# A change to a kernel

A Trainium2 kernel in raw Bass. Each change is traced through the code before it is run; then its result is given, and at the end why.

## The inputs

From the reference program:

~~~python
kernel_name = 'mk_xattn_ffn_d4_seqx_r4_d07c09'
~~~

The reference program's inputs, by name, type and shape:

~~~text
x: float32 [8, 256, 512]
ctx_1024: float32 [8, 256, 256]
fside_BxSx2_0: float32 [8, 256, 2]
mask_BxS2_bf1: bool [8, 256]
L0_xattn_Wq: float32 [512, 2048]
L0_xattn_Wk: float32 [256, 1024]
L0_xattn_Wv: float32 [256, 1024]
L0_xattn_Wo: float32 [2048, 512]
L0_ffn_router_logits: float32 [512, 8]
L0_ffn_gating_einsum: float32 [8, 2, 512, 512]
L0_ffn_linear: float32 [8, 512, 512]
L0_ffn_per_expert_scale: float32 [8]
L0_ffn_router_scale: float32 [512]
L1_xattn_Wq: float32 [512, 512]
L1_xattn_bq: float32 [512]
L1_xattn_Wk: float32 [256, 512]
L1_xattn_bk: float32 [512]
L1_xattn_Wv: float32 [256, 512]
L1_xattn_bv: float32 [512]
L1_xattn_Wkv_dca: float32 [256, 1024]
L1_xattn_bkv_dca: float32 [1024]
L1_xattn_qn_w: float32 [32]
L1_xattn_qn_b: float32 [32]
L1_xattn_kn_w: float32 [32]
L1_xattn_kn_b: float32 [32]
L1_xattn_kn_dca_w: float32 [32]
L1_xattn_kn_dca_b: float32 [32]
L1_xattn_Wo: float32 [512, 512]
L1_xattn_bo: float32 [512]
L1_ffn_W_up: float32 [2048, 512]
L1_ffn_W_gate: float32 [2048, 512]
L1_ffn_W_down: float32 [512, 2048]
L2_xattn_Wq: float32 [512, 512]
L2_xattn_Wkv: float32 [256, 1024]
L2_xattn_Wout: float32 [512, 512]
L2_xattn_bout: float32 [512]
L2_ffn_factors: float32 [8, 512, 512]
L2_ffn_bias: float32 [512]
L3_xattn_Wq: float32 [512, 2048]
L3_xattn_Wk: float32 [256, 2048]
L3_xattn_Wv: float32 [256, 2048]
L3_xattn_Wo: float32 [2048, 512]
L3_xattn_gq: float32 [128]
L3_xattn_gk: float32 [128]
L3_ffn_router_w: float32 [512, 16]
L3_ffn_router_b: float32 [16]
L3_ffn_expert_w: float32 [512, 512]
L3_ffn_expert_b: float32 [512]
~~~

## The kernel

This version passes the check below. Parts that the changes do not touch are left out, as marked.

~~~python
import concourse.bass as bass
from concourse import mybir
from concourse.alu_op_type import AluOpType as ALU
import numpy as np
ACT = mybir.ActivationFunctionType
AX = mybir.AxisListType
F32 = mybir.dt.float32
F32R = mybir.dt.float32r
BF16 = mybir.dt.bfloat16
I32 = mybir.dt.int32
U32 = mybir.dt.uint32
U8 = mybir.dt.uint8
NB, S, D, C = 8, 256, 512, 256
T = NB * S
NT = T // 128
# ... lines 16 to 19 left out
ONE = {
    "erh": 1, "eexp": 2, "cos": 3, "sin": 4, "mfh": 5, "crh": 6, "cwh": 7, "cexp": 9,
    "elt": 1, "ecount": 2, "etab": 3, "ewt": 4, "vdp": 5, "tsum": 6, "clt": 7, "cgate": 8,
    "ones": 1, "anym": 2, "mrow": 3, "onesb": 4, "erl": 5, "erlo": 6, "evar": 7, "edl": 8, "oa": 9, "first": 10, "eplace": 11, "eob": 12, "eoh": 13, "tokens": 15, "known": 16, "eow": 17, "vdd": 18, "gqk": 19, "crl": 20, "cwl": 21, "cprob": 23, "ccc": 24,
    "iota": 1, "ers": 2, "tri": 4, "places": 5, "eot": 6, "ready1": 7, "ready2": 8, "mfl": 9,
    "mask": 16, "rl_in": 48, "n_wd": 64, "n_pos": 80, "gqk_in": 128, "cw": 144,
# ... lines 26 to 29 left out
CHOICE_ON = {"ctl": "gelu", "ctp": "hh", "cta": "down"}
CTX_ON = {"ctx2": "vd0"}
# ... lines 32 to 43 stand in the diff
    def count_on(self, table):
        for name, n in table.items():
            self.base["s_" + name] = n
    def wait_ge(self, sem, value):
        if value > 0:
            value += self.base.get(sem.name, 0)
        if value > self.passed.get(sem.name, 0):
            self.passed[sem.name] = value
            self.e.wait_ge(sem, value)
    def act(self, out, in_, func, **kw):
        return self.e.activation(out, in_, func, **kw)
    def acopy(self, out, in_, **kw):
        return self.e.activation(out, in_, ACT.Copy, **kw)
    def copy(self, out, in_):
        return self.e.tensor_copy(out, in_)
    def tt(self, out, a, b, op):
        return self.e.tensor_tensor(out, a, b, op)
    def ts(self, out, a, s1, s2, op0, op1=None):
        if s2 is None:
            return self.e.tensor_scalar(out, a, s1, None, op0)
        return self.e.tensor_scalar(out, a, s1, s2, op0, op1)
# ... lines 65 to 68 left out
    def dma(self, out, in_):
        return self.e.dma_start(out, in_)
    def mm(self, out, l, r, start=True, stop=True, skip=False):
        return self.e.matmul(out, l, r, start=start, stop=stop, skip_group_check=skip)
    def mms(self, out, terms, start=True, stop=True, skip=False):
        n = len(terms)
        for i, (l, r) in enumerate(terms):
            m = self.mm(out, l, r, start and i == 0, stop and i == n - 1, skip)
        return m
# ... lines 78 to 81 left out
        self[name] = self.nc.alloc_semaphore("s_" + name)
        return self[name]
# ... lines 84 to 90 stand in the diff
def ln_rs(n, t):
    return ln_var(n, t) + (16 if n else t + 1)
def ln_xl(n, t):
    return 16 * LN_SPLIT[n] + t + 1
def ln_at(n, t):
    return 16 * n + t + 1
def stat_at(n, t):
    return 16 * (n - (n > 2)) + t + 1
class Program:
    def __init__(self, nc, ins, out):
        self.nc, self.ins, self.out = nc, ins, out
        self.names = 0
        self.S = Sems(nc)
        for name, first in (CHOICE_ON | CTX_ON | STACKS_ON).items():
            self.S[name] = self.S[first]
        self.W = {}
        self.psum = nc.alloc_psum_tensor("banks", [128, 8, 512], F32)
        self.banks = [self.psum[:, i, :] for i in range(8)]
# ... lines 109 to 112 left out
        self.XH = self.sb("XH", [128, 4, T], F32R)
        self.xl_at = self.top
        self.XL = self.sb("XL", [128, 4, T], F32R)
# ... lines 116 to 120 left out
        self.mv = self.sb("mv", [128, NT, 2], F32)
        self.rs = self.sb("rs", [128, NT], F32)
        self.st = self.sb("st", [128, NT, 6], F32)
        self.xn_at = self.top
        self.xn = self.sb("xn", [128, 2, D], F32)
# ... lines 126 to 129 left out
        self.XS = nc.dram_tensor("rows_in", (T, D), F32, kind="Internal").ap()
# ... lines 131 to 135 left out
    def at(self, name, shape, dt, offset):
        self.names += 1
        return self.nc.alloc_sbuf_tensor_at(f"{name}_{self.names}", shape, dt, offset=offset)
    def sb(self, name, shape, dt):
        t = self.at(name, shape, dt, self.top)
        self.top += wsize(shape, dt)
        assert self.top <= END, (name, self.top - END)
        return t
# ... lines 144 to 152 left out
        S = self.S
# ... lines 154 to 169 left out
    def pool_start(self, pool):
        S = self.S
        pool.e.memset(self.ident[:], 0.0).then_inc(S["const"], 1)
        pool.wait_ge(S["const"], 1)
        pool.e.affine_select(out=self.ident[:], in_=self.ident[:], compare_op=ALU.not_equal, fill=1.0,
                             base=0, pattern=[[-1, 128]], channel_multiplier=1).then_inc(S["const"], 1)
        pool.e.memset(self.mhalf[:], -0.5).then_inc(S["const"], 1)
    def dve_start(self, dve):
        S = self.S
# ... lines 179 to 187 left out
    def dve_stat(self, dve, n, t):
        S = self.S
        dve.e.bn_stats(self.st[:, t, :], self.X[:, t, :]).then_inc(S["bn"], 1)
        dve.wait_ge(S["bn"], stat_at(n, t))
        dve.e.bn_aggr(self.mv[:, t, :], self.st[:, t, :]).then_inc(S["stat"], 1)
# ... lines 193 to 195 left out
        S = self.S
# ... lines 197 to 199 left out
        S = self.S
# ... lines 201 to 208 left out
    def dve_ln_low(self, dve, n, t):
        S = self.S
        tok = slice(128 * t, 128 * t + 128)
# ... lines 212 to 214 left out
    def dve_ln(self, dve, n, t, keep=None):
        for k in self.ln_asked(n, t):
            self.dve_ln_var(dve, n, k)
        for k in ([0, 1] if t == 0 else [t + 1] if t + 1 < NT else []) if n else []:
            self.dve_ln_norm(dve, n, k, keep)
        if n in LN_SPLIT:
            self.dve_ln_low(dve, n, t)
# ... lines 222 to 224 left out
    def pool_ln(self, pool, n, t):
        S = self.S
        if n in LN_EACH:
            for k in self.ln_asked(n, t):
                pool.wait_ge(S["var"], ln_var(n, k))
                self.rsqrt(pool, self.rs[:, k:k + 1], self.sc1[:, k:k + 1]).then_inc(S["rs"], 1)
                if n == 0:
                    pool.wait_ge(S["rs"], ln_rs(0, k) - 1)
                    pool.ts(self.W[0]["nm"][:, k:k + 1], self.mv[:, k, 0:1], self.rs[:, k:k + 1], -1.0, ALU.mult, ALU.mult
                            ).then_inc(S["rs"], 1)
        elif t == 0:
            pool.wait_ge(S["var"], ln_var(n, 0))
            self.rsqrt(pool, self.rs[:], self.sc1[:]).then_inc(S["rs"], 1)
    def pe_ln(self, pe, n, t, keep=None):
        S = self.S
        xn, z = self.ln_out(t, keep), self.banks[t % 2]
        if t >= 2:
            if n in LN_SPLIT:
                pe.wait_ge(S["xl"], ln_xl(n, t - 2))
            else:
                pe.wait_ge(S["xh"], ln_at(n, t - 2))
        pe.wait_ge(S["xn"], ln_at(n, t))
        for k in range(4):
            m = self.turn(pe, z[:, 128 * k:128 * k + 128], xn[:, 128 * k:128 * k + 128])
        m.then_inc(S["ln_turned"], 1)
    def act_ln(self, act, n, t):
        S = self.S
        for k in ([0, 1] if t == 0 else [t + 1] if t + 1 < NT else []) if n == 0 else []:
            act.wait_ge(S["ln_turned"], k - 1)
            act.wait_ge(S["rs"], ln_rs(0, k))
            act.act(self.xn[:, k % 2, :], self.X[:, k, :], ACT.Identity, bias=self.W[0]["nm"][:, k:k + 1], scale=self.rs[:, k:k + 1]
                    ).then_inc(S["xn"], 1)
        tok = slice(128 * t, 128 * t + 128)
# ... lines 258 to 264 stand in the diff
        self.dve_stat(dve, n, t)
        self.dve_ln_var(dve, n, t)
    def pool_late(self, pool, n, t):
        S = self.S
# ... lines 269 to 277 stand in the diff
        if t >= 2:
            pe.wait_ge(S["xl"], ln_xl(n, t - 2))
        pe.wait_ge(S["xn"], ln_at(n, t))
        for k in range(4):
            m = self.turn(pe, z[:, 128 * k:128 * k + 128], self.xn[:, t % 2, 128 * k:128 * k + 128])
        m.then_inc(S["ln_turned"], 1)
    def act_late(self, act, n, t):
        S, tok = self.S, slice(128 * t, 128 * t + 128)
        act.wait_ge(S["ln_turned"], ln_at(n, t))
        act.acopy(self.XH[:, :, tok], self.banks[4 + t % 2][:].rearrange("p (c n) -> p c n", c=4)).then_inc(S["xh"], 1)
    def dve_late_low(self, dve, n, t):
        S, tok = self.S, slice(128 * t, 128 * t + 128)
        dve.wait_ge(S["xh"], ln_at(n, t))
        dve.tt(self.XL[:, :, tok], self.banks[4 + t % 2][:].rearrange("p (c n) -> p c n", c=4), self.XH[:, :, tok].bitcast(F32),
               ALU.subtract).then_inc(S["xl"], 1)
    def wait_xt(self, e, n, t):
        if n in LN_SPLIT:
            e.wait_ge(self.S["xl"], ln_xl(n, t))
        else:
            e.wait_ge(self.S["xh"], ln_at(n, t))
    def wide_steps(self, L):
        l0 = L == 0
# ... lines 300 to 361 left out
        if L in self.LATE:
            yield "logits", 2
    def wide_tiles(self, L):
        l0 = L == 0
# ... lines 366 to 370 left out
        def sb(name, shape, dt):
            self.place[L][name] = self.top
            w[name] = self.sb(name, shape, dt)
# ... lines 374 to 404 left out
        for n in ("mx", "nb", "sm", "rc"):
            sb(n, [128, 2, 4], F32)
        if l0:
# ... lines 408 to 410 left out
            sb("nm", [128, NT], F32)
# ... lines 412 to 417 stand in the diff
            sb("K1", [128, 4, 128], F32)
# ... lines 419 to 421 left out
        self.W[L] = w
# ... lines 423 to 430 left out
    def side_done(self, e, n):
        S, kind = self.S, self.side_load(n)[0]
        if kind == "part":
            e.wait_ge(S["n_lok"], n - 47)
# ... lines 435 to 441 left out
        S, w = self.S, self.W[0]
# ... lines 443 to 455 left out
        S, w = self.S, self.W[0]
# ... lines 457 to 465 left out
        S, w = self.S, self.W[0]
# ... lines 467 to 486 left out
        S, w, l0 = self.S, self.W[L], L == 0
# ... lines 488 to 503 left out
    def act_part(self, act, L, u):
        S, w = self.S, self.W[L]
# ... lines 506 to 511 left out
        act.acopy(w["woh"][:, j, :, :], w["wor"][:]).then_inc(S["woh"], 1)
    def dve_part(self, dve, L, u):
        S, w = self.S, self.W[L]
# ... lines 515 to 519 left out
    def act_partkv(self, act, u):
        S, w = self.S, self.W[3]
        act.wait_ge(S["wkv0"], 128 + 32 * (u + 1))
        act.wait_ge(S["vz"], 8 * u)
        act.acopy(w["kvh"][:], w["kvr"][:]).then_inc(S["kvh"], 1)
    def pool_partkv(self, pool, u):
        S, w = self.S, self.W[3]
        pool.wait_ge(S["kvh"], u + 1)
        pool.tt(w["kvl"][:], w["kvr"][:], w["kvh"][:].bitcast(F32), ALU.subtract).then_inc(S["kvl"], 1)
    def act_ctx(self, act, u):
        S, w, b = self.S, self.W[3], u % 8
        act.wait_ge(S["vz"], u)
        act.acopy(w["CH"][:], self.CTX[:, :, 256 * b:256 * b + 256]).then_inc(S["ch"], 1)
    def pool_ctx(self, pool, u):
        S, w, b = self.S, self.W[3], u % 8
        pool.wait_ge(S["ch"], u + 1)
        pool.tt(w["CL"][:], self.CTX[:, :, 256 * b:256 * b + 256], w["CH"][:].bitcast(F32), ALU.subtract).then_inc(S["cl"], 1)
    def sp_wide(self, sp, L):
        S, w, l0 = self.S, self.W[L], L == 0
# ... lines 539 to 541 left out
        for step, g in self.wide_steps(L):
            if step == "side":
# ... lines 544 to 549 stand in the diff
            sp.wait_ge(S["fsum"], 64)
            for i in range(2):
                sp.wait_ge(S[f"xs{i}"], 32 * 48)
        for name, n in [("wq", 8), ("wo", 8)]:
            sp.wait_ge(S[name], 16 * n * (1 if l0 else 2))
# ... lines 555 to 561 stand in the diff
        S, w, l0 = self.S, self.W[L], L == 0
        n = 0 if l0 else 6
        for step, u in self.wide_steps(L):
            if step == "side":
                self.pool_side(pool, u)
            if step == "ln":
                self.pool_ln(pool, n, u)
# ... lines 569 to 589 left out
    def pe_wide(self, pe, L):
        S, w, l0, banks = self.S, self.W[L], L == 0, self.banks
# ... lines 592 to 595 left out
        for step, u in self.wide_steps(L):
# ... lines 597 to 607 left out
            if step == "proj":
                g, b = u // 8, u % 8
                j = g % 2
                tok = slice(256 * b, 256 * b + 256)
# ... lines 612 to 639 left out
                for h in range(2):
                    cs = slice(128 * h, 128 * h + 128)
                    terms = []
                    for c in range(4):
                        xh, xl = self.XH[:, c, tok], self.XL[:, c, tok]
# ... lines 645 to 679 left out
            if step == "scores":
                b = u % 8
                for qt in range(2):
# ... lines 683 to 695 left out
                    for h in range(2):
                        qh, ql = (w[x][:, h, 128 * qt:128 * qt + 128] for x in ("QH", "QL"))
# ... lines 698 to 700 left out
            if step == "pv":
# ... lines 702 to 706 left out
                if l0:
                    terms = []
# ... lines 709 to 713 left out
                for h in range(0 if l0 else 2):
                    vs = slice(128 * h, 128 * h + 128)
                    terms = []
# ... lines 717 to 722 left out
            if step == "out":
# ... lines 724 to 726 left out
                ts = slice(128 * i, 128 * i + 128)
# ... lines 728 to 731 left out
                terms = []
                for h in range(2):
                    oh, ol, wh, wl = w["OH"][:, h, ts], w["OL"][:, h, ts], w["woh"][:, j, h, :], w["wol"][:, j, h, :]
                    terms += [(oh, wh), (oh, wl), (ol, wh)]
                pe.mms(z[:], terms).then_inc(S["y"], 1)
# ... lines 737 to 743 stand in the diff
        U0 = 0 if l0 else 64
# ... lines 745 to 749 left out
        for step, u in self.wide_steps(L):
# ... lines 751 to 763 left out
            if step == "proj":
                if not l0:
                    act.wait_ge(S["kz"], u + 1)
                    act.wait_ge(S["exp"], 4 * U)
                    act.act(banks[3][:], banks[1][:], ACT.Square).then_inc(S["ksq"], 1)
                if l0:
# ... lines 770 to 774 left out
                    act.acopy(w["VH"][:, u % 2, :, :], k[:, 256:512].rearrange("p (t n) -> p t n", t=2)).then_inc(S["vh"], 1)
# ... lines 776 to 786 left out
            if step == "late":
# ... lines 788 to 791 left out
                act.acopy(w["KH"][:], kk, scale=w["gqk"][:, 0:1]).then_inc(S["kh"], 1)
            if step == "scores":
                j = u % 2
                for qt in range(2):
# ... lines 796 to 799 left out
                    for h in range(2):
                        i = 2 * qt + h
                        act.act(w["P"][:, qt, h, :], z[:, 256 * h:256 * h + 256], ACT.Exp, bias=w["nb"][:, j, i:i + 1],
                                scale=SC if l0 else w["qst"][:, 1, i:i + 1], accum_out=w["sm"][:, j, i:i + 1]).then_inc(S["exp"], 1)
                if l0 and u < 63:
                    c = 256 * ((u + 1) % 8)
                    for qt in range(2):
                        act.wait_ge(S["exp"], 4 * U + 2 * qt + 2)
                        act.acopy(banks[2 + qt][:].rearrange("p (h n) -> p h n", h=2),
                                  w["mrow"][:, c:c + 256].unsqueeze(1).to_broadcast([128, 2, 256])).then_inc(S["seed"], 1)
            if step == "turn":
                for qt in range(2):
                    act.wait_ge(S["pt"], 2 * U + qt + 1)
                    act.wait_ge(S["ov"], U)
                    act.acopy(w["PH"][:, qt, :, :, :].rearrange("p k h n -> p (k h n)"), banks[4 + qt][:]).then_inc(S["ph"], 1)
            if step == "pvout":
                act.wait_ge(S["ov"], U + 1)
                act.wait_ge(S["y"], 2 * U)
                act.acopy(w["OH"][:], banks[6][:].rearrange("p (h n) -> p h n", h=2)).then_inc(S["oh"], 1)
# ... lines 819 to 825 stand in the diff
        dve.red(w["anym"][:], w["mu8"][:].rearrange("p (b s) -> p b s", b=NB), ALU.max).then_inc(S["dve_one"], 1)
        dve.ts(w["mrow"][:], w["mu8"][:], 1.0, 1e30, ALU.subtract, ALU.mult).then_inc(S["dve_one"], 1)
        dve.e.memset(w["onesb"][:], 1.0).then_inc(S["dve_one"], 1)
    def dve_wide(self, dve, L):
        S, w, l0, banks = self.S, self.W[L], L == 0, self.banks
# ... lines 831 to 835 left out
        if not l0:
            dve.wait_ge(S["load_a"], ONE["gqk_in"])
            dve.tt(w["gqk"][:], w["gq"][:, 0:1], w["gq"][:, 1:2], ALU.mult).then_inc(S["dve_one"], 1)
        for step, u in self.wide_steps(L):
# ... lines 840 to 850 left out
            if step == "proj":
                j, k = u % 2, banks[1]
                if l0:
                    dve.wait_ge(S["vh"], u + 1)
                    dve.tt(w["KL"][:, 0, :], k[:, 0:256], w["KH"][:, 0, :].bitcast(F32), ALU.subtract).then_inc(S["k0"], 1)
# ... lines 856 to 899 left out
            if step == "norm":
                j, b = u % 2, u % 8
                dve.wait_ge(S["exp"], 4 * U + 4)
                dve.e.reciprocal(w["rc"][:, j, :], w["sm"][:, j, :]).then_inc(S["n"], 1)
# ... lines 904 to 919 left out
            if step == "out":
# ... lines 921 to 923 left out
                dve.wait_ge(S["xadd"], 2 * (U - 8) + i + 1 if v >= 8 else 0)
# ... lines 925 to 946 stand in the diff
            yield "wup", j
# ... lines 948 to 957 left out
        for j in range(NBLK):
# ... lines 959 to 985 left out
            if 15 <= j < 23:
# ... lines 987 to 996 stand in the diff
            place[:] = at, end
        def sb(name, shape, dt):
            w[name] = self.at("e" + name, shape, dt, place[0])
            place[0] += wsize(shape, dt)
            assert place[0] <= place[1], name
        stand(base + 90112, END)
        sb("tok", [128, 40], I32)
# ... lines 1004 to 1007 left out
        w["end"] = place[0]
# ... lines 1009 to 1018 stand in the diff
        sb("i8", [128, NT, 8], U32)
# ... lines 1020 to 1025 left out
        sb("sm", [128, 12, NT], F32)
# ... lines 1027 to 1032 left out
        sb("pi", [128, 3, 2 * NT], I32)
        sb("pb", [128, 2, 2 * NT], F32)
# ... lines 1035 to 1041 stand in the diff
        stand(self.xh_at, self.xl_at)
        sb("xs", [128, 3, 512], F32)
        for n in ("xh", "xl", "hh", "hl"):
# ... lines 1045 to 1047 left out
        sb("os", [128, 2, 512], F32)
        self.W["e"] = w
# ... lines 1050 to 1062 stand in the diff
                    sp.wait_ge(S["dve_one"], ONE["first"])
# ... lines 1064 to 1084 left out
        sp.wait_ge(S["load_b"], ONE["esc"])
    def pool_experts(self, pool):
# ... lines 1087 to 1095 stand in the diff
        pool.e.memset(w["tri"][:], 1.0).then_inc(S["pool_one"], 1)
        pool.wait_ge(S["pool_one"], ONE["tri"] - 1)
        pool.e.affine_select(out=w["tri"][:], in_=w["tri"][:], compare_op=ALU.is_gt, fill=0.0, base=0,
                             pattern=[[1, 128]], channel_multiplier=-1).then_inc(S["pool_one"], 1)
        pool.e.iota(w["io"][:], [[1, 128]], base=0, channel_multiplier=0, allow_small_or_imprecise_dtypes=True)
        pool.e.iota(w["tid"][:], [[T, 2], [128, NT]], base=1, channel_multiplier=1, allow_small_or_imprecise_dtypes=True
                    ).then_inc(S["pool_one"], 1)
        pool.wait_ge(S["dve_one"], ONE["eob"])
# ... lines 1104 to 1110 stand in the diff
                pool.e.indirect_dma_start(w["xs"][:, j % 3, :], None, self.XS, bass.IndirectOffsetOnAxis(w["tok"][:, j:j + 1], 0)
                                          ).then_inc(S[f"rows{j % 3}"], 16)
# ... lines 1113 to 1118 left out
                self.pool_center(pool, j)
            if step == "key1" and j[0] in ("k", "dk"):
# ... lines 1121 to 1143 stand in the diff
        m.then_inc(S["pe_one"], 1)
        z, oa = banks[2], w["OA"][:].rearrange("p t e -> p (t e)")
# ... lines 1146 to 1155 left out
        for step, j in self.block_steps():
# ... lines 1157 to 1168 left out
            if step == "upper":
# ... lines 1170 to 1176 left out
                for half in range(2):
                    z = banks[2 + half]
                    pe.wait_ge(S["gelu"] if half == 0 else S["hh"], j)
                    for c in range(4):
                        xh, xl = (w[x][:, j % 2, c, :] for x in ("xh", "xl"))
# ... lines 1182 to 1213 left out
                m.then_inc(S["down"], 1)
# ... lines 1215 to 1231 stand in the diff
            if step == "turn":
                act.wait_ge(S["xs_turned"], j + 1)
                act.wait_ge(S["up"], 2 * (j - 1))
                act.acopy(w["xh"][:, j % 2, :, :].rearrange("p c n -> p (c n)"), banks[j % 2][:]).then_inc(S["n_ek"], 1)
# ... lines 1236 to 1239 left out
            if step == "mid":
                act.wait_ge(S["hh_turned"], j + 1)
                act.wait_ge(S["down"], j - 1)
                act.acopy(w["hh"][:, j % 2, :, :].rearrange("p c n -> p (c n)"), banks[4 + j % 2][:]).then_inc(S["n_eq"], 1)
            if step == "key0" and j[0] in ("k", "dk"):
                self.act_key(act, *j[:2])
    def dve_experts(self, dve):
# ... lines 1247 to 1270 stand in the diff
        for t in range(NT):
# ... lines 1272 to 1275 left out
        dve.tt(sm[:, 3, :], m8[:, :, 1], m8[:, :, 0], ALU.subtract).then_inc(S["dve_one"], 1)
        dve.wait_ge(S["act_one"], ONE["eexp"])
        b = rt(dve.ts(sm[:, 5, :], sm[:, 4, :], 1.0, None, ALU.add))
# ... lines 1279 to 1339 left out
        rt(dve.e.tensor_scalar(pi[:, 1, :], pi[:, 0, :], 127, None, ALU.bitwise_and))
# ... lines 1341 to 1347 stand in the diff
        dve.tt(w["OB"][:], w["jio"][:].unsqueeze(1).to_broadcast([128, 2 * NT, 40]), column, ALU.is_equal).then_inc(S["dve_one"], 1)
        for k in range(2):
            place = pb[:, 0, NT * k:NT * k + NT].unsqueeze(2).to_broadcast([128, NT, 128])
            dve.tt(w["OS"][:, NT * k:NT * k + NT, :], w["io"][:].unsqueeze(1).to_broadcast([128, NT, 128]), place, ALU.is_equal
                   ).then_inc(S["dve_one"], 1)
        dve.wait_ge(S["load_b"], ONE["esc"])
        for k in range(2):
            a = rt(dve.tt(tm[:], oh[:, k, :, :], w["esc"][:].unsqueeze(1).to_broadcast([128, NT, 8]), ALU.mult))
# ... lines 1356 to 1368 left out
        dve.e.tensor_scalar(w["tok"][:], w["tok"][:], T - 1, None, ALU.bitwise_and).then_inc(S["dve_one"], 1)
# ... lines 1370 to 1395 left out
        for step, j in self.block_steps():
# ... lines 1397 to 1433 left out
    PLACES = {
# ... lines 1435 to 1448 left out
    def narrow_list(self, L):
        at, places = self.PLACES[L], {}
# ... lines 1451 to 1459 left out
        for p in range(2 * NB):
            base = 16 * p
# ... lines 1462 to 1517 left out
    def narrow_tiles(self, L):
# ... lines 1519 to 1521 left out
        xl = [self.xl_at]
# ... lines 1523 to 1527 left out
        def sb(name, shape, dt):
            w[name] = self.sb("n" + name, shape, dt)
# ... lines 1530 to 1532 left out
        if l1:
# ... lines 1534 to 1559 left out
            at = self.arena + 65536
# ... lines 1561 to 1604 left out
        self.W[L] = w
# ... lines 1606 to 1613 left out
        S, w = self.S, self.W[1]
# ... lines 1615 to 1636 left out
        S, w = self.S, self.W[1]
# ... lines 1638 to 1672 left out
        S, ki = self.S, self.k_no(1, kind, t)
# ... lines 1674 to 1677 left out
        S, st, ki = self.S, self.W[1]["st"], self.k_no(1, kind, t)
# ... lines 1679 to 1683 left out
        S, st, ki = self.S, self.W[1]["st"], self.k_no(1, kind, t)
# ... lines 1685 to 1687 left out
        S, st, ki = self.S, self.W[1]["st"], self.k_no(1, kind, t)
# ... lines 1689 to 1692 left out
        S, w, ki = self.S, self.W[1], self.k_no(1, kind, t)
# ... lines 1694 to 1702 left out
        S, w = self.S, self.W[1]
# ... lines 1704 to 1736 left out
        S, w = self.S, self.W[2]
# ... lines 1738 to 1741 left out
        S, w = self.S, self.W[2]
# ... lines 1743 to 1748 left out
        S = self.S
# ... lines 1750 to 1757 left out
        S, w = self.S, self.W[2]
# ... lines 1759 to 1772 left out
        S, w = self.S, self.W[2]
# ... lines 1774 to 1790 left out
        S, b, i = self.S, t // 2, t % 2
# ... lines 1792 to 1797 left out
        S, w = self.S, self.W[2]
# ... lines 1799 to 1819 left out
        S, (kind, t) = self.S, use
# ... lines 1821 to 1833 left out
        S, (kind, a) = self.S, use
# ... lines 1835 to 1845 left out
        S = self.S
# ... lines 1847 to 1867 left out
        S, w = self.S, self.W[1]
# ... lines 1869 to 1876 left out
        S, w, l1 = self.S, self.W[L], L == 1
# ... lines 1878 to 1890 left out
        S, w, l1 = self.S, self.W[L], L == 1
# ... lines 1892 to 1898 left out
        for step, a in w["steps"]:
# ... lines 1900 to 1932 left out
        S, w = self.S, self.W["t"]
# ... lines 1934 to 1938 left out
        S = self.S
# ... lines 1940 to 1953 left out
        S, w, l1 = self.S, self.W[L], L == 1
# ... lines 1955 to 1982 left out
        for step, t in w["steps"]:
# ... lines 1984 to 2043 left out
        S, w, l1, banks = self.S, self.W[L], L == 1, self.banks
# ... lines 2045 to 2049 left out
        for step, t in w["steps"]:
# ... lines 2051 to 2171 left out
        S, w = self.S, self.W[2]
# ... lines 2173 to 2176 left out
        S, w, l1, banks = self.S, self.W[L], L == 1, self.banks
        U, SC = w["U"], w["SC"]
        z7 = banks[7][:].rearrange("p (c n) -> p c n", c=4)
        for step, t in w["steps"]:
# ... lines 2181 to 2246 left out
        S, w = self.S, self.W[1]
# ... lines 2248 to 2268 left out
        S, w = self.S, self.W[2]
# ... lines 2270 to 2293 left out
    def dve_narrow(self, dve, L):
        S, w, l1, banks = self.S, self.W[L], L == 1, self.banks
# ... lines 2296 to 2301 left out
        for step, t in w["steps"]:
# ... lines 2303 to 2330 left out
            if step == "qsc":
                q = self.queries(L, t).rearrange("p c (h d) -> p c h d", d=32)
                rs = st[:, 1, :].rearrange("p (c h) -> p c h", h=4).unsqueeze(3).to_broadcast([128, 4, 4, 32])
# ... lines 2334 to 2430 left out
        def sb(name, shape, dt):
            w[name] = self.sb("t" + name, shape, dt)
        sb("raw1", [128, 4, 512], F32)
# ... lines 2434 to 2441 left out
        sb("raw0", [128, 4, 512], F32)
# ... lines 2443 to 2451 left out
        S, w = self.S, self.W["t"]
        half, nhalf = w["s3"][:, 2, :], w["s3"][:, 3, :]
        g, W = r // 3, r % 3
# ... lines 2455 to 2467 left out
        S, w = self.S, self.W["t"]
        for step, r in self.ternary_steps():
# ... lines 2470 to 2474 left out
        S, w = self.S, self.W["t"]
        for step, u in self.ternary_steps():
# ... lines 2477 to 2491 left out
    def pe_ternary(self, pe):
        S, w, banks = self.S, self.W["t"], self.banks
        for step, u in self.ternary_steps():
# ... lines 2495 to 2497 left out
            if step == "up":
                tok = slice(256 * b, 256 * b + 256)
                self.wait_xt(pe, 3, 2 * b + 1)
                for cp in range(2):
                    for W, z in ((0, banks[2 + cp]), (1, banks[4 + cp])):
# ... lines 2503 to 2508 left out
                        for i in range(2):
                            hid = slice(256 * cp + 128 * i, 256 * cp + 128 * i + 128)
                            terms = []
# ... lines 2512 to 2516 left out
            if step == "down":
                if u == 31:
                    self.pe_narrow2_early(pe)
                for i in range(2):
# ... lines 2521 to 2524 left out
                    terms = []
# ... lines 2526 to 2534 left out
        S, w, banks = self.S, self.W["t"], self.banks
        scale = w["s3"][:, 1, :]
        for step, u in self.ternary_steps():
# ... lines 2538 to 2556 left out
        S, w, banks = self.S, self.W["t"], self.banks
# ... lines 2558 to 2560 left out
        for step, u in self.ternary_steps():
# ... lines 2562 to 2618 left out
        S = self.S
# ... lines 2620 to 2622 left out
        S, w = self.S, self.W["m"]
# ... lines 2624 to 2628 left out
        S, w = self.S, self.W["m"]
# ... lines 2630 to 2632 left out
        S, w = self.S, self.W["m"]
# ... lines 2634 to 2639 left out
        S, w = self.S, self.W["m"]
        for step, t in self.mix_steps():
# ... lines 2642 to 2653 left out
    def pe_mix(self, pe):
        S, w, banks = self.S, self.W["m"], self.banks
        for step, t in self.mix_steps():
# ... lines 2657 to 2662 left out
            if step == "mix":
                z = banks[2 + t % 4]
                tok = slice(128 * t, 128 * t + 128)
# ... lines 2666 to 2668 left out
                terms = []
                for c in range(4):
                    xh, xl = self.XH[:, c, tok], self.XL[:, c, tok]
# ... lines 2672 to 2674 left out
        for step, t in self.mix_steps():
# ... lines 2676 to 2686 left out
        S, w, banks = self.S, self.W["m"], self.banks
        for step, t in self.mix_steps():
# ... lines 2689 to 2727 left out
        w, W = {}, self.W[3]
        def sb(name, shape, dt):
            w[name] = self.sb("c" + name, shape, dt)
# ... lines 2731 to 2742 left out
        sb("sm", [128, 3, NT], F32)
# ... lines 2744 to 2763 left out
        S, w = self.S, self.W["c"]
# ... lines 2765 to 2771 left out
        S, w = self.S, self.W["c"]
# ... lines 2773 to 2779 left out
        S, w = self.S, self.W["c"]
# ... lines 2781 to 2786 left out
    def pe_choice_logits(self, pe, k):
        S, w = self.S, self.W["c"]
        z, tok = self.banks[k % 2], slice(512 * k, 512 * k + 512)
        if k == 0:
            pe.wait_ge(S["dve_one"], ONE["crl"])
            pe.wait_ge(S["ql"], 128)
            pe.wait_ge(S["qst"], 64)
            pe.wait_ge(S["kl3"], 64)
        self.wait_xt(pe, 7, 4 * k + 3)
        pe.wait_ge(S["lg"], k + 3)
        terms = []
        for c in range(4):
            xh, xl = self.XH[:, c, tok], self.XL[:, c, tok]
            terms += [(w["rh"][:, c, :], xh), (w["rh"][:, c, :], xl), (w["rl"][:, c, :], xh)]
        pe.mms(z[0:16, :], terms).then_inc(S["lz"], 1)
    def act_choice_logits(self, act, k):
        S, w = self.S, self.W["c"]
        act.wait_ge(S["lz"], k + 5)
        act.acopy(w["WK"][:, 512 * k:512 * k + 512], self.banks[k % 2][0:16, :]).then_inc(S["lg"], 1)
    def sp_choice(self, sp):
        S, w = self.S, self.W["c"]
# ... lines 2808 to 2814 left out
        S, w = self.S, self.W["c"]
# ... lines 2816 to 2835 left out
    def pe_choice(self, pe):
        S, w, banks = self.S, self.W["c"], self.banks
# ... lines 2838 to 2843 left out
        L = (w["L0"], w["L1"])
        for step, k in self.choice_steps():
            if step == "y":
                t, c = k
                z, tok = banks[4 + t % 2], slice(128 * t, 128 * t + 128)
# ... lines 2849 to 2851 left out
                xh, xl = self.XH[:, c, tok], self.XL[:, c, tok]
# ... lines 2853 to 2884 left out
        S, w, banks = self.S, self.W["c"], self.banks
# ... lines 2886 to 2889 left out
        for step, k in self.choice_steps():
# ... lines 2891 to 2909 left out
    def dve_choice(self, dve):
        S, w, banks = self.S, self.W["c"], self.banks
        LG, sm, ST = w["LG"], w["sm"], w["ST"]
# ... lines 2913 to 2923 left out
        lg = banks[2][:, 0:16 * NT].rearrange("p (t e) -> p t e", t=NT)
# ... lines 2925 to 3104 left out
        sp, S = Eng(e), self.S
# ... lines 3106 to 3145 left out
    for L, kw in ((0, 128), (3, 256)):
# ... lines 3147 to 3179 left out
    ins = {k: nc.dram_tensor("in_" + k, v.shape, mybir.dt.from_np(v.dtype), kind="ExternalInput").ap() for k, v in arrays.items()}
# ... lines 3181 to 3184 left out
~~~

## The check

Each version is built for the chip and then run in the instruction-level simulator with its race detector on. The run must end, and the outputs must be finite and agree with the reference within bounds. A version can fail by a data race, a semaphore race, a deadlock, NaN or inf, wrong values, a read of memory that it has not written, or a refusal by the build. The simulator fills memory that was never written with NaN and refuses most reads of bytes that still belong to an earlier tile.

## Change 1, to the kernel above

~~~diff
--- before.py
+++ after.py
@@ -32,12 +32,12 @@
 STACKS_ON = {"kw0": "moeu0", "kw1": "moeu1", "qw": "ht", "ra0": "up", "ra1": "xst", "rb0": "hh_turned", "rb1": "xs_turned", "sel": "n_hiq"}
 BLOCKS = {"gelu": NBLK, "hh": NBLK, "down": NBLK}
 CRANK, CBACK = (2, 5, 7), (4, 6, 8)
-EXPERTS = {"raw0": 1408, "raw1": 1408, "xs0": 1792, "xs1": 1536, "n_hik": 96, "n_lok": 96, "n_ek": 39, "n_eq": 39, "x1": 304, "vd0": 16,
+EXPERTS = {"raw0": 1408, "raw1": 1408, "xs0": 1664, "xs1": 1664, "n_hik": 96, "n_lok": 96, "n_ek": 39, "n_eq": 39, "x1": 304, "vd0": 16,
            "moeu0": 320, "moeu1": 304, "ht": 39, "hh_turned": 39, "up": 78, "xst": 39, "xs_turned": 39}
 WIDE_0 = {"vh": 64}
 NARROW_1 = {"n_qp": 16, "n_kp": 17, "n_vp": 16, "n_tq": 64, "n_tk": 64, "n_hiq": 32, "n_hik": 128, "n_loq": 32, "n_lok": 128,
             "n_eq": 103, "n_ek": 103, "n_st": 64, "n_sc": 64, "n_e": 64, "n_mx": 128, "n_pv": 32, "n_mt": 32, "n_mT": 32,
-            "xs0": 2048, "xs1": 1792, "n_o": 32, "n_r": 96, "n_y": 16, "n_vv": 16, "n_xa": 16, "n_xb": 16, "n_sel": 10}
+            "xs0": 1920, "xs1": 1920, "n_o": 32, "n_r": 96, "n_y": 16, "n_vv": 16, "n_xa": 16, "n_xb": 16, "n_sel": 10}
 class Eng:
     def __init__(self, e):
         self.e, self.passed, self.base = e, {}, {}
@@ -84,7 +84,7 @@
 def wsize(shape, dt):
     return -(-int(np.prod(shape[1:])) * mybir.dt.size(dt) // 32) * 32
 LN_SPLIT = {0: 0, 1: 1, 3: 2, 5: 3, 6: 4, 7: 5}
-LN_EACH = (0, 2, 3, 4, 5, 6, 7)
+LN_EACH = (0, 1, 2, 3, 4, 5, 6, 7)
 LN_AHEAD = (0, 5, 6)
 def ln_var(n, t):
     return sum(16 if k in LN_EACH else 1 for k in range(n)) + (t + 1 if n in LN_EACH else 1)
@@ -258,7 +258,7 @@
         src = self.banks[t % 2][:].rearrange("p (c n) -> p c n", c=4)
         act.wait_ge(S["ln_turned"], ln_at(n, t))
         act.acopy((self.XH if n in LN_SPLIT else self.XF)[:, :, tok], src).then_inc(S["xh"], 1)
-    LATE = {3: 7}
+    LATE = {0: 1, 3: 7}
     def late_tiles(self, u):
         return [t for t in (2 * u - 115, 2 * u - 114) if t >= 0] if u >= 57 else []
     def dve_late_stat(self, dve, n, t):
@@ -269,9 +269,14 @@
         pool.wait_ge(S["var"], ln_var(n, t))
         self.rsqrt(pool, self.rs[:, t:t + 1], self.sc1[:, t:t + 1]).then_inc(S["rs"], 1)
         pool.wait_ge(S["ln_turned"], ln_at(n, t - 2))
+        if n == 1 and t >= 2:
+            pool.wait_ge(S[f"xs{t % 2}"], 32 * 48 + 16 * (t // 2))
         pool.wait_ge(S["rs"], ln_rs(n, t))
         pool.ts(self.xn[:, t % 2, :], self.X[:, t, :], self.mv[:, t, 0:1], self.rs[:, t:t + 1], ALU.subtract, ALU.mult
                 ).then_inc(S["xn"], 1)
+    def sp_late(self, sp, t):
+        sp.wait_ge(self.S["xn"], ln_at(1, t))
+        sp.dma(self.XS[128 * t:128 * t + 128, :], self.xn[:, t % 2, :]).then_inc(self.S[f"xs{t % 2}"], 16)
     def pe_late(self, pe, n, t, U0):
         S, z = self.S, self.banks[4 + t % 2]
         pe.wait_ge(S["pl"], 2 * (U0 + min(57 + (t + 1) // 2, 63)) + 2)
@@ -412,6 +417,10 @@
             sb("mrow", [128, T], BF16)
             for n, dt in (("sraw", F32), ("shi", F32R), ("slo", F32R)):
                 sb(n, [128, 2, 512], dt)
+            sb("rl", [128, 4, 8], F32)
+            sb("rsc", [128, 4], F32)
+            sb("rh", [128, 4, 8], F32R)
+            sb("rlo", [128, 4, 8], F32R)
         else:
             sb("gq", [128, 2], F32)
             sb("gqk", [128, 1], F32)
@@ -544,6 +553,12 @@
                 self.sp_side(sp, g)
             if step == "choice" and g == 56:
                 self.sp_choice_early(sp)
+            if l0 and step == "proj" and g == 40:
+                sp.wait_ge(S["load_a"], ONE["mask"])
+                sp.dma(w["rl"][:], self.ins["L0_ffn_router_logits"]).then_inc(S["load_a"], 16)
+                sp.dma(w["rsc"][:], self.ins["L0_ffn_router_scale"]).then_inc(S["load_a"], 16)
+            if l0 and step == "out" and 56 <= g[0] and g != (63, 1):
+                self.sp_late(sp, 2 * (g[0] - 56) + g[1])
             if step == "fetch" and g < 8 and not (l0 and g == 0):
                 self.sp_fetch(sp, L, g)
         if l0:
@@ -555,7 +570,7 @@
         sp.wait_ge(S["wkv0"], 128 if l0 else 384)
         sp.wait_ge(S["wkv1"], 128)
         if l0:
-            sp.wait_ge(S["load_a"], ONE["mask"])
+            sp.wait_ge(S["load_a"], ONE["rl_in"])
             sp.wait_ge(S["ctx"], 16)
             sp.wait_ge(S["ctx2"], 16)
     def pool_wide(self, pool, L):
@@ -737,7 +752,7 @@
             if step == "late_ln":
                 self.pe_late(pe, self.LATE[L], u, U0)
             if step == "logits":
-                self.pe_choice_logits(pe, u)
+                (self.pe_route_logits if l0 else self.pe_choice_logits)(pe, u)
     def act_wide(self, act, L):
         S, w, l0, banks = self.S, self.W[L], L == 0, self.banks
         n = 0 if l0 else 6
@@ -819,7 +834,10 @@
             if step == "late_ln":
                 self.act_late(act, self.LATE[L], u)
             if step == "logits":
-                self.act_choice_logits(act, u)
+                (self.act_route_logits if l0 else self.act_choice_logits)(act, u)
+            if l0 and step == "proj" and u == 49:
+                act.wait_ge(S["dve_one"], ONE["erl"])
+                act.acopy(w["rh"][:], w["rl"][:]).then_inc(S["act_one"], 1)
     def dve_mask(self, dve):
         S, w = self.S, self.W[0]
         dve.wait_ge(S["load_a"], ONE["mask"])
@@ -925,22 +943,15 @@
                 dve.tt(self.X[:, t, :], self.X[:, t, :], banks[7][:], ALU.add).then_inc(S["xadd"], 1)
                 if v >= 56:
                     dve.wait_ge(S["xadd"], 2 * U + i + 1)
-                    if L in self.LATE:
-                        self.dve_late_stat(dve, self.LATE[L], t)
-                    else:
-                        self.dve_stat(dve, 1, t)
+                    self.dve_late_stat(dve, self.LATE[L], t)
+            if l0 and step == "proj" and u == 48:
+                dve.wait_ge(S["load_a"], ONE["rl_in"])
+                dve.tt(w["rl"][:], w["rl"][:], w["rsc"][:].unsqueeze(2).to_broadcast([128, 4, 8]), ALU.mult).then_inc(S["dve_one"], 1)
+            if l0 and step == "proj" and u == 50:
+                dve.wait_ge(S["act_one"], ONE["erh"])
+                dve.tt(w["rlo"][:], w["rl"][:], w["rh"][:].bitcast(F32), ALU.subtract).then_inc(S["dve_one"], 1)
             if step == "late_ln" and (l0 or u >= 9):
                 self.dve_late_low(dve, self.LATE[L], u)
-    def route_steps(self):
-        k = 0
-        for t in range(NT):
-            yield "ln", t
-            if t >= 4 * k + 5:
-                yield "group", k
-                k += 1
-        while k < 4:
-            yield "group", k
-            k += 1
     KEYS = {3: ("dv", 0), 5: ("dk", 0), 10: ("size", 0), 24: ("k", 0), 28: ("k", 1)}
     def block_steps(self):
         for j in range(3):
@@ -987,10 +998,9 @@
                 yield "center", j - 15
     def expert_tiles(self):
         base = self.arena
-        w = {}
+        w = {n: self.W[0][n] for n in ("rl", "rsc", "rh", "rlo")}
         w["WU"] = self.at("WU", [128, 2 * 8192], F32R, base)
         w["WD"] = self.at("WD", [128, 2 * 4096], F32R, self.xl_at)
-        w["XN"] = self.at("XN", [128, NT, D], F32, base + 32768)
         w["lgT"] = self.at("elgT", [8, T], F32, self.xl_at + 8192)
         place = [0, 0]
         def stand(at, end):
@@ -1009,10 +1019,6 @@
         stand(base + 65536, base + 90112)
         sb("OB", [128, 2 * NT, 40], F32)
         sb("OX", [128, 2, 2 * NT, 40], F32R)
-        sb("rl", [128, 4, 8], F32)
-        sb("rsc", [128, 4], F32)
-        sb("rh", [128, 4, 8], F32R)
-        sb("rlo", [128, 4, 8], F32R)
         sb("esc", [128, 8], F32)
         sb("LG", [128, NT, 8], F32)
         sb("m8", [128, NT, 8], F32)
@@ -1035,7 +1041,7 @@
         sb("gh", [128, 2 * NT], F32R)
         sb("tf", [1, 1], F32)
         w["OS"] = self.at("eOS", [128, 2 * NT, 128], F32R, self.xl_at + 16384)
-        stand(self.xn_at, self.xn_at + 4096)
+        stand(base + 32768, base + 65536)
         sb("io", [128, 128], F32)
         sb("ge", [1, 40, 8], F32)
         sb("eb", [1, 8, 40], F32)
@@ -1050,13 +1056,9 @@
     FFN1 = ["L1_ffn_W_up", "L1_ffn_W_gate", "L1_ffn_W_down"]
     def sp_experts(self, sp):
         S, w = self.S, self.W["e"]
-        sp.dma(w["rl"][:], self.ins["L0_ffn_router_logits"]).then_inc(S["load_a"], 16)
-        sp.dma(w["rsc"][:], self.ins["L0_ffn_router_scale"]).then_inc(S["load_a"], 16)
         sp.dma(w["esc"][:], self.bcast(self.ins["L0_ffn_per_expert_scale"])).then_inc(S["load_b"], 16)
         EI = w["EI"]
-        for t in range(NT):
-            sp.wait_ge(S["xn"], ln_at(1, t))
-            sp.dma(self.XS[128 * t:128 * t + 128, :], w["XN"][:, t, :]).then_inc(S["xs0"], 16)
+        self.sp_late(sp, NT - 1)
         for step, j in self.block_steps():
             if step in ("wup", "wdown"):
                 if j == 0:
@@ -1087,9 +1089,6 @@
         S, w = self.S, self.W["e"]
         pool.e.iota(w["i8f"][:], [[1, 8]], base=0, channel_multiplier=0, allow_small_or_imprecise_dtypes=True)
         pool.e.iota(w["jio"][:], [[1, 40]], base=0, channel_multiplier=0, allow_small_or_imprecise_dtypes=True).then_inc(S["pool_one"], 1)
-        for step, t in self.route_steps():
-            if step == "ln":
-                self.pool_ln(pool, 1, t)
         pool.wait_ge(S["dve_one"], ONE["evar"])
         self.rsqrt(pool, w["sm"][:, 2, :], w["sm"][:, 1, :]).then_inc(S["pool_one"], 1)
         pool.wait_ge(S["pe_one"], ONE["elt"])
@@ -1104,7 +1103,8 @@
         number = w["tid"][:].rearrange("p k t -> p (k t)").unsqueeze(2).to_broadcast([128, 2 * NT, 40])
         pool.tt(w["OX"][:, 0, :, :], w["OB"][:], number, ALU.mult).then_inc(S["pool_one"], 1)
         pool.wait_ge(S["dve_one"], ONE["tokens"])
-        pool.wait_ge(S["xs0"], 32 * 48 + 16 * NT)
+        for i in range(2):
+            pool.wait_ge(S[f"xs{i}"], 32 * 48 + 8 * NT)
         for step, j in self.block_steps():
             if step == "rows":
                 pool.wait_ge(S["xs_turned"], j - 2)
@@ -1121,23 +1121,28 @@
                 self.pool_key_rs(pool, *j[:2])
             if step == "key2" and j[0] in ("k", "dk"):
                 self.pool_key_rows(pool, *j[:2])
+    def pe_route_logits(self, pe, k):
+        S, w = self.S, self.W["e"]
+        z, tok = self.banks[k % 2], slice(512 * k, 512 * k + 512)
+        if k == 0:
+            pe.wait_ge(S["dve_one"], ONE["erlo"])
+            pe.wait_ge(S["ql"], 64)
+            pe.wait_ge(S["k0"], 128)
+        pe.wait_ge(S["lg"], k - 1)
+        self.wait_xt(pe, 1, 4 * k + 3)
+        terms = []
+        for c in range(4):
+            xh, xl = self.XH[:, c, tok], self.XL[:, c, tok]
+            terms += [(w["rh"][:, c, :], xh), (w["rh"][:, c, :], xl), (w["rlo"][:, c, :], xh)]
+        pe.mms(z[0:8, :], terms).then_inc(S["lz"], 1)
+    def act_route_logits(self, act, k):
+        S, w = self.S, self.W["e"]
+        act.wait_ge(S["lz"], k + 1)
+        act.acopy(w["lgT"][:, 512 * k:512 * k + 512], self.banks[k % 2][0:8, :]).then_inc(S["lg"], 1)
     def pe_experts(self, pe):
         S, w, banks = self.S, self.W["e"], self.banks
-        for step, t in self.route_steps():
-            if step == "ln":
-                self.pe_ln(pe, 1, t, w["XN"])
-            else:
-                z = banks[4 + t % 2]
-                tok = slice(512 * t, 512 * t + 512)
-                if t == 0:
-                    pe.wait_ge(S["dve_one"], ONE["erlo"])
-                pe.wait_ge(S["lg"], t - 1)
-                self.wait_xt(pe, 1, 4 * t + 3)
-                terms = []
-                for c in range(4):
-                    xh, xl = self.XH[:, c, tok], self.XL[:, c, tok]
-                    terms += [(w["rh"][:, c, :], xh), (w["rh"][:, c, :], xl), (w["rlo"][:, c, :], xh)]
-                pe.mms(z[0:8, :], terms).then_inc(S["lz"], 1)
+        self.pe_late(pe, 1, NT - 1, 0)
+        self.pe_route_logits(pe, 3)
         pe.wait_ge(S["lg"], 4)
         for t in range(NT):
             m = self.turn(pe, banks[2][:, 8 * t:8 * t + 8], w["lgT"][:, 128 * t:128 * t + 128])
@@ -1215,17 +1220,8 @@
     def act_experts(self, act):
         S, w, banks = self.S, self.W["e"], self.banks
         sm = w["sm"]
-        act.wait_ge(S["dve_one"], ONE["erl"])
-        act.acopy(w["rh"][:], w["rl"][:]).then_inc(S["act_one"], 1)
-        for step, t in self.route_steps():
-            if step == "ln":
-                self.act_ln(act, 1, t)
-                act.wait_ge(S["xn"], ln_at(1, t))
-                act.wait_ge(S["esq"], t - 1)
-                act.act(banks[6 + t % 2][:], w["XN"][:, t, :], ACT.Square, accum_out=sm[:, 0, t:t + 1]).then_inc(S["esq"], 1)
-            else:
-                act.wait_ge(S["lz"], t + 1)
-                act.acopy(w["lgT"][:, 512 * t:512 * t + 512], banks[4 + t % 2][0:8, :]).then_inc(S["lg"], 1)
+        self.act_late(act, 1, NT - 1)
+        self.act_route_logits(act, 3)
         act.wait_ge(S["dve_one"], ONE["edl"])
         act.act(sm[:, 4, :], sm[:, 3, :], ACT.Exp).then_inc(S["act_one"], 1)
         for step, j in self.block_steps():
@@ -1247,24 +1243,20 @@
         S, w, banks = self.S, self.W["e"], self.banks
         sm, LG, m8, i8, oh, OA, cu, pos, tm, e8, n8, eb, EI = (
             w[k] for k in ("sm", "LG", "m8", "i8", "oh", "OA", "cu", "pos", "tm", "e8", "n8", "eb", "EI"))
-        dve.wait_ge(S["load_a"], ONE["rl_in"])
-        dve.tt(w["rl"][:], w["rl"][:], w["rsc"][:].unsqueeze(2).to_broadcast([128, 4, 8]), ALU.mult).then_inc(S["dve_one"], 1)
-        dve.wait_ge(S["act_one"], ONE["erh"])
-        dve.tt(w["rlo"][:], w["rl"][:], w["rh"][:].bitcast(F32), ALU.subtract).then_inc(S["dve_one"], 1)
-        for step, t in self.route_steps():
-            if step == "ln":
-                self.dve_ln(dve, 1, t, w["XN"])
+        self.dve_late_low(dve, 1, NT - 1)
         count = [0]
         def rt(instruction):
             count[0] += 1
             instruction.then_inc(S["rt"], 1)
             return count[0]
-        dve.wait_ge(S["esq"], NT)
-        dve.ts(sm[:, 1, :], sm[:, 0, :], 1.0 / 512, 1e-6, ALU.mult, ALU.add).then_inc(S["dve_one"], 1)
+        dve.wait_ge(S["rs"], ln_rs(1, NT - 1))
+        a = rt(dve.tt(sm[:, 0, :], self.mv[:, :, 1], self.rs[:], ALU.mult))
+        dve.wait_ge(S["rt"], a)
+        a = rt(dve.tt(sm[:, 0, :], sm[:, 0, :], self.rs[:], ALU.mult))
+        dve.wait_ge(S["rt"], a)
+        dve.ts(sm[:, 1, :], sm[:, 0, :], 1e-6, 512.0, ALU.add, ALU.mult).then_inc(S["dve_one"], 1)
         dve.wait_ge(S["pool_one"], ONE["ers"])
-        a = rt(dve.ts(sm[:, 2, :], sm[:, 2, :], 512.0 ** -0.5, None, ALU.mult))
         dve.wait_ge(S["pe_one"], ONE["elt"])
-        dve.wait_ge(S["rt"], a)
         a = rt(dve.tt(LG[:], banks[2][:, 0:128].rearrange("p (t e) -> p t e", t=NT),
                       sm[:, 2, :].unsqueeze(2).to_broadcast([128, NT, 8]), ALU.mult))
         dve.wait_ge(S["rt"], a)
@@ -1341,7 +1333,8 @@
         a = rt(dve.e.tensor_scalar(pi[:, 2, :], pi[:, 0, :], 7, None, ALU.arith_shift_right))
         dve.wait_ge(S["rt"], a)
         dve.wait_ge(S["pool_one"], ONE["places"])
-        dve.wait_ge(S["xs0"], 32 * 48 + 16 * NT)
+        for i in range(2):
+            dve.wait_ge(S[f"xs{i}"], 32 * 48 + 8 * NT)
         dve.copy(pb[:], pi[:, 1:3, :]).then_inc(S["dve_one"], 1)
         dve.wait_ge(S["dve_one"], ONE["eplace"])
         column = pb[:, 1, :].unsqueeze(2).to_broadcast([128, 2 * NT, 40])
~~~

### Trace

1. Hunks in order.
- Constants: `xs0`/`xs1` become 1664 each in `EXPERTS` and 1920 each in `NARROW_1`. `LN_EACH` gains 1 and `LATE` gains `0: 1`.
- `pool_late`: an `xs` wait for n == 1. New `sp_late` sends `xn` to `XS`.
- `wide_tiles(0)`: `rl`, `rsc`, `rh`, `rlo` move there (128+32+128+128 = 416 bytes).
- `sp_wide`: router loads at proj 40, `sp_late` at out 56 to 63. The end wait becomes `rl_in`.
- `pe_wide`/`act_wide`: route logits chosen for L0, `rh` made at proj 49.
- `dve_wide`: late statistics for both layers, `rl` at proj 48, `rlo` at 50. `route_steps` is gone.
- `expert_tiles`: XN removed; `io`, `ge`, `eb` move from `xn_at` to `base + 32768`.
- `sp`/`pool`/`pe`/`act`/`dve_experts`: only tile 15 and logits group 3 remain, the `esq` square pass is gone, and the variance comes from `mv` and `rs`.

2. `xs` totals. The side traffic gives 32*48 = 1536 on each. Tiles 0, 2, .., 14 add 8*16 = 128 to `xs0` and odd tiles the same to `xs1`: 1664 each. `32 * 48 + 8 * NT` = 1536+128 agrees. The narrow totals keep their increment of 256: 1920 each. The counts match.

3. Slot reuse of `xn`. Tile 2 waits `xs0` >= 1536+16, which is tile 0's DMA. Tile 3 waits `xs1` >= 1552. Tile 14 waits 1536+112, meaning tiles 0 to 12. `ln_turned` >= `ln_at(1, t-2)` covers the PE reader: 15 for t = 0, the last LN0 user of slot 0, and 16 for t = 1. Both readers are covered before each overwrite. At most one late DMA per semaphore is in flight, since SP issues t+2 only after pool has seen t land.

4. Could a late `xs` increment fill in for a side DMA? The pool threshold 1552 needs all 1536 side increments plus one late DMA, provided no side DMA on `xs` is issued after the first late one. The SP wait at the end of `sp_wide` is for 1536 after late DMAs were added. By then SP has waited `xn` for tile 14, which follows pool's waits for tiles 12 and 13 on both semaphores, and those exceed 1536. Where the side steps stop, and the waits of the side consumers, are left out. This stays an open risk.

5. LN counters. Before, n=1 had one `var`; now it has 16. `ln_var(1,t)` = 16+t+1, and `ln_rs(1,t)` = 32+t+1. LN0 contributes 32 `rs` increments, so tile 0 of n=1 is 33 and tile 15 is 48. For n=2 the base becomes 32+16 = 48. `stat_at(1,t)` = 16+t+1 and `ln_xl(1,t)` = 16+t+1 as before. Consistent.

6. Who runs `pool_late` for tile 15? `pool_experts` no longer has an LN loop. DVE runs `dve_late_stat` for every out with v >= 56, tile 15 included. The pool caller sits in lines left out. The printed L3 path has the same shape, with statistics for all 16 tiles in the wide phase. Nothing printed contradicts a pool call on (63,1), but it is not shown.

7. SP order. At out (56,0) SP blocks on `xn` >= 17, at (63,0) on `xn` >= 31. Tile 14 needs `ln_turned` of tile 12, and `late_tiles(63)` = [11, 12]. PE's wait for tile 12 is `pl` >= 2*63+2 = 128, made by attention work whose inputs were fetched at g < 8 of earlier steps. No needed SP load is visible behind the blocked wait. Tile 15 is excluded by `g != (63, 1)` and sent first in `sp_experts`, where PE, ACT and DVE also do tile 15. No cycle appears.

8. Router operands. `load_a`: 16 for mask, then two DMAs, total 48 = `rl_in`. The two share a semaphore, but the only threshold waited for is the full 48. `dve_one`: mask work gives 2, 3, 4; `erl` is 5, `erlo` 6, `evar` 7. `act_one`: `erh` 1, `eexp` 2. DVE at 48, ACT at 49, DVE at 50 form a forward chain. PE waits `erlo` at k == 0. All writers precede readers.

9. Logits banks. Groups use banks 0 and 1, the projection banks. PE waits `ql` >= 64 and `k0` >= 128. One `k0` increment per unit is printed for the L0 K low part; a second one falls in left-out lines. 128 needs two per unit, which suits K and V low parts. For k = 2 the wait is `lg` >= 1, which frees bank 0; k = 3 waits 2. `z[0:8]` with a stationary width of 8 is legal and within one bank.

10. `lgT` at `xl_at + 8192` lies on XL chunk 1. XL has 2048*4 = 8192 bytes per chunk, so `lgT` column n lies exactly on XL[0:8, 1, n]. ACT writes columns 512k.. only after `lz` k+1, when PE has finished reading those tokens. Group 2's copy touches tokens 1024 to 1535, while late tiles 12 to 15 write 1536 onwards. The overlap is harmless.

11. XH and XL being overwritten for n=1 while the last head still projects: tile t comes from unit 56 + t//2, whose projection precedes its output on PE, and MATMULs complete in program order. ACT writes XH after `ln_turned`. Ordered. Banks 4 and 5 alternate with the P transposes. PE waits `pl` before the late turn; the reverse wait is left out but L3 needs it too.

12. Variance. xn has zero mean, and mean(xn²) = var*rs². New: sm1 = (var*rs²+1e-6)*512, so rsqrt equals the old rsqrt times 512^-0.5. The removed scaling of `sm[:, 2]` goes with its `rt` wait. The DVE steps wait on each other through `rt`, and `rs` >= 48 precedes them.

13. `io`, `ge`, `eb` at `base + 32768` now stand under WU's second half (WU is 65536 bytes). The weight load for block 1 must wait until DVE has read `io` for both OS halves. Block 0 waits `first` and fills only the lower 32768 bytes. The block 1 wait is left out; the table has `known` = 16, after the OS increments 13 and 14. XN stood in the same bytes, with its DMAs ordered through DVE's `xs` wait before `eplace` (11), so the block 1 load already waited for at least that. A wait of only 11 would race; a wait for the later experts' indices would not.

14. Early pool iotas over L0 tiles: if pool finishes tile 15 in the wide phase, it has waited for `var` after `xadd` 128, hence after PE's last output. `rh` and `rlo` are still read by PE for group 3. Their offset sits behind `mrow` and 12 KiB of side buffers, but the sum cannot be formed.

15. Weighing: every printed count, slot and formula closes. The riskiest new access is `xn` being read by the XS DMA while pool refills it, closed by `pool.wait_ge(S[f"xs{t % 2}"], 32 * 48 + 16 * (t // 2))`. Remaining doubt is a data race on `io` under WU, or on `rh`/`rlo` under expert tiles, neither shown by the printed lines. The forecast is a pass.

Verdict before the run: it passes the check (chance of passing: 73 in 100).

### Result

The version passed the check. It also gave the right result on a Trainium2 chip.

## Why change 1 passed

A near version failed with a data race:

~~~text
RaceCondition: Single-core race (core 0)
WRITE(eio_82_130) without proper synchronization with prior op READ(xn_11_59) that updates s_xs0 to 1664, but this WRITE only waited on s_xs0 >= 1648. The prior op is SDMA packets on HWDGE queue of SP (qSPDynamicHW) engines 0,1,2,3,4,5,6,7,8,9,10,11,12,13,14,15 (#427 on engine 0).
Prior Instruction I-48890 :  SP DMACopy wait:S[s_xn]>=31 out=[dt.float32@rows_in_set+917504:[[512, 128], [1, 512]]] in=[dt.float32@xn_11_59_set:[[1024, 128], [1, 512]]] queue=qSPDynamicHW mode=Copy oob_is_err=True cce_op=AluOpType.bypass single_packet=False ant_dge_precooked=True  update:S[s_xs0]+=16
[cut]
~~~

From that version to this one:

~~~diff
--- before.py
+++ after.py
@@ -1042,5 +1042,5 @@
         sb("tf", [1, 1], F32)
         w["OS"] = self.at("eOS", [128, 2 * NT, 128], F32R, self.xl_at + 16384)
-        stand(self.xn_at, self.xn_at + 4096)
+        stand(base + 32768, base + 65536)
         sb("io", [128, 128], F32)
         sb("ge", [1, 40, 8], F32)
~~~

The easiest place to break is the memory of `xn`. Late normalisation of tile 14 fills slot 0 of `xn`, and `sp_late` then sends it to `XS` by a DMA that raises `xs0` from 1648 to 1664. Pool's last wait on `xs0` inside `pool_late` is for tile 14: `32 * 48 + 16 * (t // 2)` = 1536 + 112 = 1648. Tile 15 waits on `xs1`. Pool's wait for 1664 on both semaphores comes only before the row gathers, after the iota of `io`.

The near version kept `stand(self.xn_at, self.xn_at + 4096)`, so `io` (512 bytes) lay on slot 0. The message names that pair: WRITE of `eio_82_130` against the READ of `xn_11_59` by I-48890, whose output offset 917504 = 14 * 128 * 512 is tile 14, with 1648 waited and 1664 needed.

Here `stand(base + 32768, base + 65536)` takes `io`, `ge` and `eb` off `xn`. Before the change, `sp_experts` sent the rows from `XN`, so no row DMA read `xn`. The rule comes from the message and the code. The DMA page agrees that only the full increment shows that a DMA has finished.

The trace in hindsight. The forecast was right, but the reasons close only part of the risk. Step 3 closes the refill of `xn`. Step 13 looks only at the new home of `io` under `WU` and never asks what the old home would have met: the tile 14 DMA still reading `xn`. Step 15 therefore names the refill wait as the key line, while the `stand` line also decides.

No step that bears on the result is false. Step 7 has one slip: in `sp_experts` the load of `esc` is issued before the tile 15 row DMA, so that DMA is not sent first. The recount agrees on 1664, 1920, 1648, `ln_rs` 33 and 48, `pl` 128 and `lgT` at chunk 1.

Steps 4, 6, 9, 11, 13 and 14 rested on left-out lines; step 13 guessed at the block 1 wait. The pass settles those doubts for the checker, and the chip run gave the right result.

To carry over. When a change makes a DMA read a buffer that was idle before, list every later tile placed on the same bytes. Compare each writer's last wait on that DMA's semaphore with the value its final transfer reaches.
